# A change to a kernel

A Trainium2 kernel in raw Bass. Each change is traced through the code before it is run; then its result is given, and at the end why.

## The inputs

From the reference program:

~~~python
kernel_name = 'mk_dlrm_tower_d1_rec_r8_313ef2'
~~~

The reference program's inputs, by name, type and shape:

~~~text
r_dense_features: float32 [512, 128]
ids: int32 [512, 26]
tbl_0: float32 [1000, 128]
tbl_1: float32 [125000, 128]
tbl_2: float32 [1000, 128]
tbl_3: float32 [1250, 128]
tbl_4: float32 [1000, 128]
tbl_5: float32 [1250, 128]
tbl_6: float32 [1000, 128]
tbl_7: float32 [12500, 128]
tbl_8: float32 [12500, 128]
tbl_9: float32 [1250, 128]
tbl_10: float32 [1000, 128]
tbl_11: float32 [12500, 128]
tbl_12: float32 [1000, 128]
tbl_13: float32 [12500, 128]
tbl_14: float32 [1250, 128]
tbl_15: float32 [1000, 128]
tbl_16: float32 [1000, 128]
tbl_17: float32 [1000, 128]
tbl_18: float32 [1000, 128]
tbl_19: float32 [1000, 128]
tbl_20: float32 [12500, 128]
tbl_21: float32 [1000, 128]
tbl_22: float32 [12500, 128]
tbl_23: float32 [1000, 128]
tbl_24: float32 [1250, 128]
tbl_25: float32 [1250, 128]
W_top1: float32 [607, 512]
b_top1: float32 [512]
W_top2: float32 [512, 256]
b_top2: float32 [256]
W_top3: float32 [256, 1]
~~~

## The kernel

This version passes the check below. Lines that stand in the diff are not repeated here, as marked.

~~~python
import concourse.bass as bass
from concourse import mybir
from contextlib import ExitStack
P = 128
BATCH, D = 512, 128
TABLES = 26
TILES = BATCH // P
FEATURES = TABLES + 1
SLOTS = 32
H1, H2 = 512, 256
ONEHOT_TABLES = (0, 2, 4, 6, 10, 12)
GATHERED_TABLES = tuple(f for f in range(TABLES) if f not in ONEHOT_TABLES)
SLOT_TABLE = ONEHOT_TABLES + GATHERED_TABLES
N_ONEHOT, N_GATHERED = len(ONEHOT_TABLES), len(GATHERED_TABLES)
TABLE_ROWS = 1024
ROW_BLOCKS = TABLE_ROWS // P
TURN = 4
TURNS = -(-N_GATHERED // TURN)
# ... lines 19 to 46 stand in the diff
    return "scalar"
def drains(step):
    upto = RING[: RING.index(step) + 1]
    return sum(drained_by(s) == drained_by(step) for s in upto)
def dlrm_tower(nc, dense, ids, ids_rows, tables, onehot_tables, w1_dense, w1_pairs, w2, w3, b1, b2,
               identity, row_numbers, row_pick, out):
    f32, f32r, f16, i32 = (mybir.dt.float32, mybir.dt.float32r, mybir.dt.float16, mybir.dt.int32)
    ALU = mybir.AluOpType
    ACT = mybir.ActivationFunctionType
    ctx = ExitStack()
    with ctx:
        def sb(name, shape, dt):
            return ctx.enter_context(nc.sbuf_tensor(name, shape, dt))
        def psum(name, shape):
            return ctx.enter_context(nc.psum_tensor(name, shape, f32))
        def sem(name):
            return ctx.enter_context(nc.semaphore(name))
        ids_sb = sb("ids_sb", [P, TILES, TABLES], i32)
        ids_int = sb("ids_int", [N_ONEHOT, BATCH], i32)
        ids_half = sb("ids_half", [N_ONEHOT, BATCH], f16)
# ... lines 67 to 103 stand in the diff
        cleared = sem("cleared")
        ids_half_ready = sem("ids_half_ready")
        hi_ready = sem("hi_ready")
        lo_ready = sem("lo_ready")
        onehot_ready = sem("onehot_ready")
        wd_ready = sem("wd_ready")
# ... lines 110 to 121 stand in the diff
        y_filled = sem("y_filled")
        y_ready = sem("y_ready")
        block = ctx.enter_context(nc.Block())
        def tile(t):
            return slice(t * P, (t + 1) * P)
        def turned(q):
# ... lines 128 to 182 stand in the diff
        def _(pe):
            def take_bank(step):
                n = RING.index(step)
                if n >= 2:
                    pe.wait_ge(drained[drained_by(RING[n - 2])], drains(RING[n - 2]))
                return ring[n % 2]
            for step in STEPS:
                kind = step[0]
                if kind == "dense":
                    bank = take_bank(step)
                    pe.wait_ge(dense_landed, 32)
                    for t in range(TILES):
                        last = nc.tensor.transpose(bank[:, tile(t)], dense_sb[:, t, :], ident[:])
                    last.then_inc(ring_filled, 1)
                elif kind == "ids":
                    i = step[1]
                    bank = take_bank(step)
                    if i == 0:
                        pe.wait_ge(ids_half_ready, 1)
                    nc.tensor.matmul(bank[:], pick[:, i, :], ids_half[:], start=True, stop=True).then_inc(ring_filled, 1)
# ... lines 203 to 212 stand in the diff
                elif kind == "turn":
                    _, t, q = step
                    bank = take_bank(step)
                    if q == 0 and t == 0:
# ... lines 217 to 267 stand in the diff
                        pe.wait_ge(y_ready, t)
                    for m in range(H2 // P):
                        for k in range(H1 // P):
# ... lines 271 to 277 stand in the diff
                    for k in range(H2 // P):
                        last = nc.tensor.matmul(y_ps, w3_sb[:, k:k + 1], h2[:, k, :],
                                                start=(k == 0), stop=(k == H2 // P - 1))
# ... lines 281 to 331 stand in the diff
                    if t >= 1:
                        act.wait_ge(y_filled, t)
# ... lines 334 to 340 stand in the diff
                                         y_ps.rearrange("p (s g) -> p s g", s=QUADS), ACT.Copy).then_inc(y_ready, 1)
# ... lines 342 to 394 stand in the diff
                    if t >= 1:
                        dve.wait_ge(y_filled, t)
                    for m in range(H2 // P):
                        last = nc.vector.tensor_scalar(h2[HIGH, m, :], h2_ps[HIGH, tile(m)], b2_sb[HIGH, m:m + 1], 0.0,
                                                       ALU.add, ALU.max)
                    last.then_inc(h2_vector, 1)
def layouts(inputs):
    import numpy as np
    def array(name):
        return np.ascontiguousarray(inputs[name])
    w1 = array("W_top1")
    w1_pairs = np.zeros((QUADS, SLOTS, K_TILES, H1), w1.dtype)
    feature = [0] + [1 + f for f in SLOT_TABLE]
    first = {}
    row = D
    for f in range(FEATURES):
        for g in range(f + 1, FEATURES):
            first[f, g] = row
            row += 1
    for c in range(1, FEATURES):
        for r in range(c):
            a, b = sorted((feature[r], feature[c]))
            w1_pairs[(c - 1) % QUADS, r, (c - 1) // QUADS] = w1[first[a, b]]
    onehot_tables = np.zeros((N_ONEHOT, TABLE_ROWS, D), w1.dtype)
    for i, f in enumerate(ONEHOT_TABLES):
        table = array(f"tbl_{f}")
        onehot_tables[i, :len(table)] = table
    ids = array("ids")
    out = {
# ... lines 424 to 432 stand in the diff
        "b2": np.ascontiguousarray(array("b_top2").reshape(H2 // P, P).T),
        "identity": np.eye(P, dtype=np.float32),
        "row_numbers": np.arange(TABLE_ROWS, dtype=np.float32).reshape(P, ROW_BLOCKS),
        "row_pick": np.repeat(np.eye(N_ONEHOT, dtype=np.float16)[:, :, None], P, axis=2),
    }
    for f in GATHERED_TABLES:
        out[f"tbl_{f}"] = array(f"tbl_{f}")
    return out
def kernel(**inputs):
    import numpy as np
    import concourse.bacc as bacc
    from concourse.bass_utils import run_bass_kernel_spmd
    nc = bacc.Bacc("TRN2", target_bir_lowering=False, num_devices=1)
    arrays, aps = {}, {}
    for name, a in layouts(inputs).items():
        arrays[f"in_{name}"] = a
        aps[name] = nc.dram_tensor(f"in_{name}", a.shape, mybir.dt.from_np(a.dtype), kind="ExternalInput").ap()
    out = nc.dram_tensor("out", (1, BATCH), mybir.dt.float32, kind="ExternalOutput").ap()
    tables = {f: aps.pop(f"tbl_{f}") for f in GATHERED_TABLES}
    dlrm_tower(nc, tables=tables, out=out, **aps)
    result = run_bass_kernel_spmd(nc, [arrays], core_ids=[0])
    return result.results[0]["out"].reshape(BATCH, 1)
~~~

## The check

Each version is built for the chip and then run in the instruction-level simulator with its race detector on. The run must end, and the outputs must be finite and agree with the reference within bounds. A version can fail by a data race, a semaphore race, a deadlock, NaN or inf, wrong values, a read of memory that it has not written, or a refusal by the build. The simulator fills memory that was never written with NaN and refuses most reads of bytes that still belong to an earlier tile. The race detector takes semaphore waits and drains, with what follows from them, as order. Queue order serves between TensorE's matmuls and transposes, except in the row-tile case below; on another engine it does not order a compute instruction's write after an earlier compute instruction's read, whatever the distance. It also counts as data races, when nothing orders them, two engines on one PSUM bank and 32-partition quadrant, reads included; two matmuls from different row tiles of one tiling mode into one bank and quadrant; and two Pool instructions in which different Q7 cores both read or both write the same 16 partitions, the cores being counted from each operand's start partition. A wait on an engine's compute instruction covers its earlier compute instructions. Most reads of SBUF or PSUM bytes last written under another tensor's name are refused, padding included.

## Change 1, to the kernel above

~~~diff
--- before.py
+++ after.py
@@ -19,28 +19,36 @@
 COLUMNS = FEATURES - 1
 LOW, HIGH = slice(0, 64), slice(64, 128)
 QUADS = 4
-GROUPS = P // QUADS // 2
+CHUNKS = 4
+GROUPS = P // QUADS // CHUNKS
 K_TILES = -(-COLUMNS // QUADS)
+PAIR_ROWS = COLUMNS
+GRAM_ROWS = (QUADS - 1) * SLOTS + PAIR_ROWS
 SPLIT_RING = 2
+WIDE = ROW_BLOCKS * D
+W_STAGES = -(-K_TILES * H1 // WIDE)
+STAGES = N_ONEHOT + W_STAGES + 1
 def columns_of(j):
     return len(range(j, COLUMNS, QUADS))
 def schedule():
-    steps = [("dense",), ("ids", 0)]
+    steps = [("ids", 0), ("dense",)]
     for i in range(N_ONEHOT):
         if i + 1 < N_ONEHOT:
             steps.append(("ids", i + 1))
         steps.append(("onehot", i))
+    steps += [("split_w", n) for n in range(W_STAGES + 1)]
     steps += [("turn", 0, q) for q in range(TURNS)]
     for t in range(TILES):
         ahead = [("turn", t + 1, q) for q in range(TURNS)] if t + 1 < TILES else []
-        for own in (("gram", t, 0), ("gram", t, 1), ("layer1", t), ("layer2", t), ("layer3", t)):
-            steps.append(own)
+        steps += [("gram", t, c) for c in range(CHUNKS)]
+        for own in (("layer1", t), ("turn_h1", t), ("layer2", t), ("layer3", t)):
             if ahead:
                 steps.append(ahead.pop(0))
+            steps.append(own)
         steps += ahead
     return steps
 STEPS = schedule()
-RING = [s for s in STEPS if s[0] in ("dense", "ids", "onehot", "turn")]
+RING = [s for s in STEPS if s[0] in ("dense", "ids", "onehot", "turn", "turn_h1")]
 def drained_by(step):
     if step[0] == "turn" and step[2] % 2 == 1:
         return "vector"
@@ -67,37 +75,40 @@
         pick = sb("pick", [N_ONEHOT, N_ONEHOT, P], f16)
         ident = sb("ident", [P, P], f32)
         row_no = sb("row_no", [P, ROW_BLOCKS], f32)
-        dense_sb = sb("dense_sb", [P, TILES, D], f32)
-        rows = sb("rows", [P, TILES, N_GATHERED, D], f32)
-        table_sb = sb("table_sb", [P, SPLIT_RING, ROW_BLOCKS, D], f32)
+        rows = sb("rows", [P, 2, N_GATHERED, D], f32)
+        staged = sb("staged", [P, SPLIT_RING, WIDE], f32)
         table_hi = sb("table_hi", [P, SPLIT_RING, ROW_BLOCKS, D], f32r)
         table_lo = sb("table_lo", [P, SPLIT_RING, ROW_BLOCKS, D], f32r)
         ids_bc = sb("ids_bc", [P, 2, BATCH], f16)
         onehot = sb("onehot", [P, 2, ROW_BLOCKS, BATCH], f32r)
         eT = sb("eT", [P, BATCH, SLOTS], f32)
         denseT = sb("denseT", [P, TILES, QUADS, P // QUADS], f32)
-        pairs = sb("pairs", [P, 2, K_TILES, QUADS, P // QUADS], f32)
-        wd2 = sb("wd2", [P, 2, H1], f32)
+        pairs = sb("pairs", [P, K_TILES, QUADS, P // QUADS], f32)
+        denseT_hi = sb("denseT_hi", [P, TILES, P], f32r)
+        denseT_lo = sb("denseT_lo", [P, TILES, P], f32r)
+        pairs_hi = sb("pairs_hi", [P, K_TILES, QUADS, P // QUADS], f32r)
+        pairs_lo = sb("pairs_lo", [P, K_TILES, QUADS, P // QUADS], f32r)
         wd = sb("wd", [P, H1], f32)
-        wp = sb("wp", [P, K_TILES, H1], f32)
+        w1_hi = sb("w1_hi", [P, K_TILES + 1, H1], f32r)
+        w1_lo = sb("w1_lo", [P, K_TILES + 1, H1], f32r)
         w2_sb = sb("w2_sb", [P, H1 // P, H2], f32)
         w3_sb = sb("w3_sb", [P, H2 // P], f32)
         b1_sb = sb("b1_sb", [P, H1 // P], f32)
         b2_sb = sb("b2_sb", [P, H2 // P], f32)
+        h1_rows = sb("h1_rows", [P, H1], f32)
+        dense_sb = h1_rows[:].rearrange("p (t d) -> p t d", t=TILES)
         h1 = sb("h1", [P, H1 // P, P], f32)
         h2 = sb("h2", [P, H2 // P, P], f32)
-        y = sb("y", [1, BATCH], f32)
+        y = ids_int[0:1, :].bitcast(f32)
         ring = [psum(f"ring{n}", [P, 512]) for n in range(2)]
-        gram = psum("gram", [P, GROUPS, P])
-        h1_ps = psum("h1_ps", [P, H1 // P, P])
+        gram = psum("gram", [P, 2, GROUPS, P])
+        h1_ps = psum("h1_ps", [P, H1])
         h2_ps = psum("h2_ps", [P, 512])
         y_ps = h2_ps[0:1, H2:H2 + P]
         ids_landed = sem("ids_landed")
         id_rows_landed = sem("id_rows_landed")
         dense_landed = sem("dense_landed")
-        table_landed = [sem(f"table_landed{n}") for n in range(SPLIT_RING)]
-        wd_landed = sem("wd_landed")
-        w1_landed = sem("w1_landed")
+        stage_landed = [sem(f"stage_landed{n}") for n in range(SPLIT_RING)]
         mlp_landed = sem("mlp_landed")
         rows_landed = [[sem(f"rows_landed{t}_{q}") for q in range(TURNS)] for t in range(TILES)]
         out_written = sem("out_written")
@@ -110,12 +121,14 @@
         ring_filled = sem("ring_filled")
         drained = {"scalar": sem("drained_scalar"), "vector": sem("drained_vector")}
         dense_copied = sem("dense_copied")
+        dense_lo_ready = sem("dense_lo_ready")
         gram_filled = sem("gram_filled")
         pairs_scalar = sem("pairs_scalar")
         pairs_vector = sem("pairs_vector")
+        pairs_hi_ready = sem("pairs_hi_ready")
+        pairs_lo_ready = sem("pairs_lo_ready")
         h1_filled = sem("h1_filled")
-        h1_scalar = sem("h1_scalar")
-        h1_vector = sem("h1_vector")
+        h1_copied = sem("h1_copied")
         h2_filled = sem("h2_filled")
         h2_scalar = sem("h2_scalar")
         h2_vector = sem("h2_vector")
@@ -128,55 +141,74 @@
             return range(q * TURN, min((q + 1) * TURN, N_GATHERED))
         def drain_target(step):
             if step[0] == "dense":
-                return eT[:, :, 0], BATCH
+                return eT[:, :, 0]
             if step[0] == "onehot":
-                return eT[:, :, 1 + step[1]], BATCH
+                return eT[:, :, 1 + step[1]]
             _, t, q = step
             slot = 1 + N_ONEHOT + q * TURN
             n = len(turned(q))
-            return eT[:, tile(t), slot:slot + n].rearrange("p b f -> p f b"), n * P
+            return eT[:, tile(t), slot:slot + n].rearrange("p b f -> p f b")
         def drain_source(step):
             bank = ring[RING.index(step) % 2]
             if step[0] == "turn":
                 n = len(turned(step[2]))
                 return bank[:, 0:n * P].rearrange("p (f b) -> p f b", f=n)
             return bank[:, 0:BATCH]
-        def pairs_parts(t, half, s, j):
+        def groups(c):
+            return slice(c * GROUPS, (c + 1) * GROUPS)
+        def pairs_parts(c, s, j):
             n = columns_of(j)
-            at = slice(half * GROUPS, (half + 1) * GROUPS)
             first = s * COLUMNS + j
-            src = gram[32 * s:32 * s + 32, :, first:first + QUADS * (n - 1) + 1:QUADS]
-            return (pairs[32 * j:32 * j + 32, t % 2, 0:n, s, at], src.rearrange("p g k -> p k g"))
+            src = gram[SLOTS * s:SLOTS * s + PAIR_ROWS, c % 2, :, first:first + QUADS * (n - 1) + 1:QUADS]
+            return pairs[SLOTS * j:SLOTS * j + PAIR_ROWS, 0:n, s, groups(c)], src.rearrange("p g k -> p k g")
+        def chunk_of(part, c):
+            return part[:, :, :, groups(c)]
+        def stage_parts(n):
+            slot = n % SPLIT_RING
+            if n < N_ONEHOT:
+                return (staged[:, slot].rearrange("p (k d) -> p k d", d=D), table_hi[:, slot], table_lo[:, slot])
+            if n == STAGES - 1:
+                return wd[:], w1_hi[:, K_TILES], w1_lo[:, K_TILES]
+            k = slice((n - N_ONEHOT) * (WIDE // H1), min((n - N_ONEHOT + 1) * (WIDE // H1), K_TILES))
+            size = k.stop - k.start
+            return (staged[:, slot, 0:size * H1].rearrange("p (k m) -> p k m", m=H1), w1_hi[:, k], w1_lo[:, k])
+        def stage_source(n):
+            if n < N_ONEHOT:
+                return onehot_tables[n]
+            if n == STAGES - 1:
+                return w1_dense
+            at = (n - N_ONEHOT) * WIDE
+            return w1_pairs[:, at:min(at + WIDE, K_TILES * H1)]
         @block.sync
         def _(sp):
             sp.dma_start(ids_sb[:], ids.rearrange("(t p) f -> p t f", p=P)).then_inc(ids_landed, 16)
             sp.dma_start(ids_int[:], ids_rows).then_inc(id_rows_landed, 16)
             sp.dma_start(pick[:], row_pick).then_inc(id_rows_landed, 16)
             sp.dma_start(row_no[:], row_numbers).then_inc(id_rows_landed, 16)
-            for i in range(min(SPLIT_RING, N_ONEHOT)):
-                sp.dma_start(table_sb[:, i], onehot_tables[i]).then_inc(table_landed[i], 16)
-                if i == 0:
-                    sp.dma_start(dense_sb[:], dense.rearrange("(t p) d -> p t d", p=P)).then_inc(dense_landed, 16)
+            for n in range(STAGES):
+                if n >= SPLIT_RING:
+                    sp.wait_ge(lo_ready, n - SPLIT_RING + 1)
+                source = stage_source(n)
+                sp.dma_start(staged[:, n % SPLIT_RING, 0:source.shape[1]], source).then_inc(stage_landed[n % SPLIT_RING], 16)
+                if n == 0:
+                    sp.dma_start(dense_sb, dense.rearrange("(t p) d -> p t d", p=P)).then_inc(dense_landed, 16)
                     sp.dma_start(ident[:], identity).then_inc(dense_landed, 16)
-            sp.dma_start(wd2[:], w1_dense).then_inc(wd_landed, 16)
-            for i in range(SPLIT_RING, N_ONEHOT):
-                sp.wait_ge(lo_ready, i - SPLIT_RING + 1)
-                sp.dma_start(table_sb[:, i % SPLIT_RING], onehot_tables[i]).then_inc(table_landed[i % SPLIT_RING], 16)
-            sp.dma_start(wp[:], w1_pairs).then_inc(w1_landed, 16)
             sp.dma_start(w2_sb[:], w2).then_inc(mlp_landed, 16)
             sp.dma_start(w3_sb[:], w3).then_inc(mlp_landed, 16)
             sp.dma_start(b1_sb[:], b1).then_inc(mlp_landed, 16)
             sp.dma_start(b2_sb[:], b2).then_inc(mlp_landed, 16)
             sp.wait_ge(y_ready, TILES)
-            sp.dma_start(out, y[:]).then_inc(out_written, 16)
+            sp.dma_start(out, y).then_inc(out_written, 16)
             sp.wait_ge(out_written, 16)
         @block.gpsimd
         def _(pool):
             pool.wait_ge(ids_landed, 16)
             for t in range(TILES):
                 for g, f in enumerate(GATHERED_TABLES):
+                    if t >= 2 and g % TURN == 0:
+                        pool.wait_ge(ring_filled, RING.index(("turn", t - 2, g // TURN)) + 1)
                     nc.gpsimd.indirect_dma_start(
-                        rows[:, t, g, :], None, tables[f],
+                        rows[:, t % 2, g, :], None, tables[f],
                         bass.IndirectOffsetOnAxis(ap=ids_sb[:, t, f:f + 1], axis=0),
                     ).then_inc(rows_landed[t][g // TURN], 16)
         @block.tensor
@@ -203,10 +235,11 @@
                 elif kind == "onehot":
                     i = step[1]
                     bank = take_bank(step)
-                    pe.wait_ge(lo_ready, i + 1)
-                    for k in range(ROW_BLOCKS):
-                        pe.wait_ge(onehot_ready, i * ROW_BLOCKS + k + 1)
-                        for n, part in enumerate((table_hi, table_lo)):
+                    for n, (part, ready) in enumerate(((table_hi, hi_ready), (table_lo, lo_ready))):
+                        pe.wait_ge(ready, i + 1)
+                        for k in range(ROW_BLOCKS):
+                            if n == 0:
+                                pe.wait_ge(onehot_ready, i * ROW_BLOCKS + k + 1)
                             last = nc.tensor.matmul(bank[:], part[:, i % SPLIT_RING, k, :], onehot[:, i % 2, k, :],
                                                     start=(k == 0 and n == 0), stop=(k == ROW_BLOCKS - 1 and n == 1))
                     last.then_inc(ring_filled, 1)
@@ -217,51 +250,55 @@
                         pe.wait_ge(dense_landed, 32)
                     pe.wait_ge(rows_landed[t][q], 16 * len(turned(q)))
                     for n, g in enumerate(turned(q)):
-                        last = nc.tensor.transpose(bank[:, n * P:(n + 1) * P], rows[:, t, g, :], ident[:])
+                        last = nc.tensor.transpose(bank[:, n * P:(n + 1) * P], rows[:, t % 2, g, :], ident[:])
                     last.then_inc(ring_filled, 1)
                 elif kind == "gram":
-                    _, t, half = step
-                    if half == 0:
+                    _, t, c = step
+                    if c == 0:
                         pe.wait_ge(cleared, 2)
                         for who in ("scalar", "vector"):
-                            mine = [s for s in RING if drained_by(s) == who and not (s[0] == "turn" and s[1] > t)]
-                            pe.wait_ge(drained[who], drains(mine[-1]))
-                    chunk = 2 * t + half
-                    if chunk >= 1:
-                        pe.wait_ge(pairs_scalar, chunk)
-                        pe.wait_ge(pairs_vector, chunk)
+                            slots = [s for s in RING if s[0] in ("dense", "onehot") or s[:2] == ("turn", t)]
+                            pe.wait_ge(drained[who], max(drains(s) for s in slots if drained_by(s) == who))
+                    chunk = CHUNKS * t + c
+                    if chunk >= 2:
+                        pe.wait_ge(pairs_scalar, chunk - 1)
+                        pe.wait_ge(pairs_vector, chunk - 1)
                     for g in range(GROUPS):
-                        b = t * P + (half * GROUPS + g) * QUADS
+                        b = t * P + (c * GROUPS + g) * QUADS
                         last = nc.tensor.matmul(
-                            gram[:, g, 0:QUADS * COLUMNS],
-                            eT[:, b:b + QUADS, :].rearrange("p b f -> p (b f)"),
+                            gram[0:GRAM_ROWS, c % 2, g, 0:QUADS * COLUMNS],
+                            eT[:, b:b + QUADS, :].rearrange("p b f -> p (b f)")[:, 0:GRAM_ROWS],
                             eT[:, b:b + QUADS, 1:FEATURES], start=True, stop=True)
                     last.then_inc(gram_filled, 1)
                 elif kind == "layer1":
                     t = step[1]
                     if t == 0:
-                        pe.wait_ge(w1_landed, 16)
-                        pe.wait_ge(wd_ready, 1)
-                        pe.wait_ge(dense_copied, 1)
-                    pe.wait_ge(pairs_scalar, 2 * t + 2)
-                    pe.wait_ge(pairs_vector, 2 * t + 2)
-                    if t >= 1:
-                        pe.wait_ge(h1_scalar, t)
-                        pe.wait_ge(h1_vector, t)
+                        pe.wait_ge(lo_ready, STAGES)
+                        pe.wait_ge(dense_lo_ready, 1)
+                    else:
+                        pe.wait_ge(h1_copied, t)
+                    pe.wait_ge(pairs_lo_ready, CHUNKS * (t + 1))
+                    k_tiles = [(denseT_hi[:, t], denseT_lo[:, t])]
+                    k_tiles += [(pairs_hi[:, k].rearrange("p s g -> p (s g)"), pairs_lo[:, k].rearrange("p s g -> p (s g)"))
+                                for k in range(K_TILES)]
+                    for n, (high, low) in enumerate(k_tiles):
+                        k = (n - 1) % (K_TILES + 1)
+                        nc.tensor.matmul(h1_ps[:], high, w1_hi[:, k], start=(n == 0), stop=False)
+                        nc.tensor.matmul(h1_ps[:], high, w1_lo[:, k], start=False, stop=False)
+                        last = nc.tensor.matmul(h1_ps[:], low, w1_hi[:, k], start=False, stop=(n == K_TILES))
+                    last.then_inc(h1_filled, 1)
+                elif kind == "turn_h1":
+                    t = step[1]
+                    bank = take_bank(step)
+                    pe.wait_ge(h1_copied, t + 1)
                     for m in range(H1 // P):
-                        nc.tensor.matmul(h1_ps[:, m, :], wd[:, tile(m)], denseT[:, t].rearrange("p s g -> p (s g)"),
-                                         start=True, stop=False)
-                        for k in range(K_TILES):
-                            last = nc.tensor.matmul(h1_ps[:, m, :], wp[:, k, tile(m)],
-                                                    pairs[:, t % 2, k].rearrange("p s g -> p (s g)"),
-                                                    start=False, stop=(k == K_TILES - 1))
-                    last.then_inc(h1_filled, 1)
+                        last = nc.tensor.transpose(bank[:, tile(m)], h1_rows[:, tile(m)], ident[:])
+                    last.then_inc(ring_filled, 1)
                 elif kind == "layer2":
                     t = step[1]
                     if t == 0:
                         pe.wait_ge(mlp_landed, 64)
-                    pe.wait_ge(h1_scalar, t + 1)
-                    pe.wait_ge(h1_vector, t + 1)
+                    pe.wait_ge(drained["scalar"], drains(("turn_h1", t)))
                     if t >= 1:
                         pe.wait_ge(h2_scalar, t)
                         pe.wait_ge(h2_vector, t)
@@ -271,7 +308,7 @@
                             last = nc.tensor.matmul(h2_ps[:, tile(m)], w2_sb[:, k, tile(m)], h1[:, k, :],
                                                     start=(k == 0), stop=(k == H1 // P - 1))
                     last.then_inc(h2_filled, 1)
-                else:
+                elif kind == "layer3":
                     t = step[1]
                     pe.wait_ge(h2_scalar, t + 1)
                     pe.wait_ge(h2_vector, t + 1)
@@ -281,51 +318,67 @@
                     last.then_inc(y_filled, 1)
         @block.scalar
         def _(act):
-            def split_high(i):
-                act.wait_ge(table_landed[i % SPLIT_RING], 16 * (i // SPLIT_RING + 1))
-                if i >= SPLIT_RING:
-                    act.wait_ge(ring_filled, RING.index(("onehot", i - SPLIT_RING)) + 1)
-                nc.scalar.activation(table_hi[:, i % SPLIT_RING], table_sb[:, i % SPLIT_RING], ACT.Copy).then_inc(hi_ready, 1)
+            def split_high(n):
+                if n == STAGES - 1:
+                    act.wait_ge(wd_ready, 1)
+                else:
+                    act.wait_ge(stage_landed[n % SPLIT_RING], 16 * (n // SPLIT_RING + 1))
+                if SPLIT_RING <= n < N_ONEHOT:
+                    act.wait_ge(ring_filled, RING.index(("onehot", n - SPLIT_RING)) + 1)
+                whole, high, _ = stage_parts(n)
+                nc.scalar.activation(high, whole, ACT.Copy).then_inc(hi_ready, 1)
             for step in STEPS:
                 kind = step[0]
-                if kind in ("dense", "ids", "onehot", "turn"):
-                    if drained_by(step) != "scalar":
-                        continue
-                    if kind == "ids":
-                        split_high(step[1])
+                if kind == "ids":
+                    i = step[1]
                     act.wait_ge(ring_filled, RING.index(step) + 1)
-                    if kind == "ids":
-                        i = step[1]
-                        if i >= 2:
-                            act.wait_ge(onehot_ready, (i - 1) * ROW_BLOCKS)
-                        nc.scalar.activation(ids_bc[:, i % 2, :], drain_source(step), ACT.Copy).then_inc(drained["scalar"], 1)
-                    elif kind == "dense":
-                        nc.scalar.activation(
-                            denseT[:], drain_source(step).rearrange("p (t g s) -> p t s g", t=TILES, s=QUADS),
-                            ACT.Copy).then_inc(dense_copied, 1)
-                    if kind != "ids":
-                        to, _ = drain_target(step)
-                        nc.scalar.activation(to, drain_source(step), ACT.Copy).then_inc(drained["scalar"], 1)
+                    if i >= 2:
+                        act.wait_ge(onehot_ready, (i - 1) * ROW_BLOCKS)
+                    nc.scalar.activation(ids_bc[:, i % 2, :], drain_source(step), ACT.Copy).then_inc(drained["scalar"], 1)
+                    split_high(i)
+                elif kind == "split_w":
+                    split_high(N_ONEHOT + step[1])
+                elif kind == "dense":
+                    act.wait_ge(ring_filled, RING.index(step) + 1)
+                    nc.scalar.activation(
+                        denseT[:], drain_source(step).rearrange("p (t g s) -> p t s g", t=TILES, s=QUADS),
+                        ACT.Copy).then_inc(dense_copied, 1)
+                    nc.scalar.activation(drain_target(step), drain_source(step), ACT.Copy).then_inc(drained["scalar"], 1)
+                    act.wait_ge(dense_copied, 1)
+                    nc.scalar.activation(denseT_hi[:], denseT[:].rearrange("p t s g -> p t (s g)"),
+                                         ACT.Copy).then_inc(dense_copied, 1)
+                elif kind in ("onehot", "turn") and drained_by(step) == "scalar":
+                    act.wait_ge(ring_filled, RING.index(step) + 1)
+                    nc.scalar.activation(drain_target(step), drain_source(step), ACT.Copy).then_inc(drained["scalar"], 1)
                 elif kind == "gram":
-                    _, t, half = step
-                    act.wait_ge(gram_filled, 2 * t + half + 1)
-                    if half == 0 and t >= 2:
-                        act.wait_ge(h1_filled, t - 1)
+                    _, t, c = step
+                    chunk = CHUNKS * t + c
+                    act.wait_ge(gram_filled, chunk + 1)
+                    if t >= 1 and c == 0:
+                        act.wait_ge(pairs_lo_ready, CHUNKS * t)
+                    if chunk == 0:
+                        act.wait_ge(cleared, 2)
                     for s in (0, 1):
                         for j in range(QUADS):
-                            to, of = pairs_parts(t, half, s, j)
+                            to, of = pairs_parts(c, s, j)
                             last = nc.scalar.activation(to, of, ACT.Copy)
                     last.then_inc(pairs_scalar, 1)
-                elif kind == "layer1":
+                    act.wait_ge(pairs_scalar, chunk + 1)
+                    act.wait_ge(pairs_vector, chunk + 1)
+                    if t >= 1 and c == 0:
+                        act.wait_ge(h1_filled, t)
+                    nc.scalar.activation(chunk_of(pairs_hi, c), chunk_of(pairs, c), ACT.Copy).then_inc(pairs_hi_ready, 1)
+                elif kind == "turn_h1":
                     t = step[1]
                     if t == 0:
                         act.wait_ge(mlp_landed, 64)
                     else:
                         act.wait_ge(h2_filled, t)
-                    act.wait_ge(h1_filled, t + 1)
+                    act.wait_ge(ring_filled, RING.index(step) + 1)
                     for m in range(H1 // P):
-                        last = nc.scalar.activation(h1[LOW, m, :], h1_ps[LOW, m, :], ACT.Relu, bias=b1_sb[LOW, m:m + 1])
-                    last.then_inc(h1_scalar, 1)
+                        last = nc.scalar.activation(h1[:, m, :], ring[RING.index(step) % 2][:, tile(m)], ACT.Relu,
+                                                    bias=b1_sb[:, m:m + 1])
+                    last.then_inc(drained["scalar"], 1)
                 elif kind == "layer2":
                     t = step[1]
                     act.wait_ge(h2_filled, t + 1)
@@ -334,7 +387,7 @@
                     for m in range(H2 // P):
                         last = nc.scalar.activation(h2[LOW, m, :], h2_ps[LOW, tile(m)], ACT.Relu, bias=b2_sb[LOW, m:m + 1])
                     last.then_inc(h2_scalar, 1)
-                else:
+                elif kind == "layer3":
                     t = step[1]
                     act.wait_ge(y_filled, t + 1)
                     nc.scalar.activation(y[:, tile(t)].rearrange("p (g s) -> p s g", s=QUADS),
@@ -342,53 +395,63 @@
         @block.vector
         def _(dve):
             nc.vector.memset(eT[:, :, FEATURES:SLOTS], 0.0).then_inc(cleared, 1)
-            nc.vector.memset(pairs[64:128, :, K_TILES - 1], 0.0).then_inc(cleared, 1)
+            nc.vector.memset(pairs[:], 0.0).then_inc(cleared, 1)
             dve.wait_ge(id_rows_landed, 48)
             nc.vector.tensor_copy(ids_half[:], ids_int[:]).then_inc(ids_half_ready, 1)
+            def split_low(n):
+                if n == STAGES - 1:
+                    dve.wait_ge(stage_landed[n % SPLIT_RING], 16 * (n // SPLIT_RING + 1))
+                    nc.vector.tensor_tensor(wd[:], staged[:, n % SPLIT_RING, 0:H1], staged[:, n % SPLIT_RING, H1:2 * H1],
+                                            ALU.add).then_inc(wd_ready, 1)
+                dve.wait_ge(hi_ready, n + 1)
+                if SPLIT_RING <= n < N_ONEHOT:
+                    dve.wait_ge(ring_filled, RING.index(("onehot", n - SPLIT_RING)) + 1)
+                whole, high, low = stage_parts(n)
+                nc.vector.tensor_tensor(low, whole, high.bitcast(f32), ALU.subtract).then_inc(lo_ready, 1)
             for step in STEPS:
                 kind = step[0]
                 if kind == "ids":
                     i = step[1]
-                    slot = i % SPLIT_RING
-                    dve.wait_ge(hi_ready, i + 1)
-                    if i >= SPLIT_RING:
-                        dve.wait_ge(ring_filled, RING.index(("onehot", i - SPLIT_RING)) + 1)
-                    nc.vector.tensor_tensor(table_lo[:, slot], table_sb[:, slot], table_hi[:, slot].bitcast(f32),
-                                            ALU.subtract).then_inc(lo_ready, 1)
                     dve.wait_ge(drained["scalar"], drains(step))
                     if i >= 2:
                         dve.wait_ge(ring_filled, RING.index(("onehot", i - 2)) + 1)
                     for k in range(ROW_BLOCKS):
                         nc.vector.tensor_scalar(onehot[:, i % 2, k, :], ids_bc[:, i % 2, :], row_no[:, k:k + 1], None,
                                                 ALU.is_equal).then_inc(onehot_ready, 1)
+                    split_low(i)
+                elif kind == "split_w":
+                    split_low(N_ONEHOT + step[1])
+                    if step[1] == 0:
+                        dve.wait_ge(dense_copied, 2)
+                        nc.vector.tensor_tensor(denseT_lo[:], denseT[:].rearrange("p t s g -> p t (s g)"),
+                                                denseT_hi[:].bitcast(f32), ALU.subtract).then_inc(dense_lo_ready, 1)
                 elif kind == "turn" and drained_by(step) == "vector":
                     dve.wait_ge(ring_filled, RING.index(step) + 1)
-                    to, _ = drain_target(step)
-                    nc.vector.tensor_copy(to, drain_source(step)).then_inc(drained["vector"], 1)
+                    nc.vector.tensor_copy(drain_target(step), drain_source(step)).then_inc(drained["vector"], 1)
                 elif kind == "gram":
-                    _, t, half = step
-                    if t == 0 and half == 0:
-                        dve.wait_ge(wd_landed, 16)
-                        nc.vector.tensor_tensor(wd[:], wd2[:, 0], wd2[:, 1], ALU.add).then_inc(wd_ready, 1)
-                    dve.wait_ge(gram_filled, 2 * t + half + 1)
-                    if half == 0 and t >= 2:
-                        dve.wait_ge(h1_filled, t - 1)
+                    _, t, c = step
+                    chunk = CHUNKS * t + c
+                    dve.wait_ge(gram_filled, chunk + 1)
+                    if t >= 1 and c == 0:
+                        dve.wait_ge(pairs_lo_ready, CHUNKS * t)
+                    if chunk == 0:
+                        dve.wait_ge(cleared, 2)
                     for s in (2, 3):
                         for j in range(QUADS):
-                            to, of = pairs_parts(t, half, s, j)
+                            to, of = pairs_parts(c, s, j)
                             last = nc.vector.tensor_copy(to, of)
                     last.then_inc(pairs_vector, 1)
+                    dve.wait_ge(pairs_hi_ready, chunk + 1)
+                    if t >= 1 and c == 0:
+                        dve.wait_ge(h1_filled, t)
+                    nc.vector.tensor_tensor(chunk_of(pairs_lo, c), chunk_of(pairs, c), chunk_of(pairs_hi, c).bitcast(f32),
+                                            ALU.subtract).then_inc(pairs_lo_ready, 1)
                 elif kind == "layer1":
                     t = step[1]
-                    if t == 0:
-                        dve.wait_ge(mlp_landed, 64)
-                    else:
-                        dve.wait_ge(h2_filled, t)
                     dve.wait_ge(h1_filled, t + 1)
-                    for m in range(H1 // P):
-                        last = nc.vector.tensor_scalar(h1[HIGH, m, :], h1_ps[HIGH, m, :], b1_sb[HIGH, m:m + 1], 0.0,
-                                                       ALU.add, ALU.max)
-                    last.then_inc(h1_vector, 1)
+                    if t >= 1:
+                        dve.wait_ge(ring_filled, RING.index(("turn_h1", t - 1)) + 1)
+                    nc.vector.tensor_copy(h1_rows[:], h1_ps[:]).then_inc(h1_copied, 1)
                 elif kind == "layer2":
                     t = step[1]
                     dve.wait_ge(h2_filled, t + 1)
@@ -424,9 +487,9 @@
         "dense": array("r_dense_features"),
         "ids": ids,
         "ids_rows": np.ascontiguousarray(ids.T[list(ONEHOT_TABLES)]),
-        "onehot_tables": onehot_tables.reshape(N_ONEHOT, P, ROW_BLOCKS, D),
-        "w1_dense": np.ascontiguousarray(np.stack([w1[:D], w1[row:row + D]], axis=1)),
-        "w1_pairs": w1_pairs.reshape(P, K_TILES, H1),
+        "onehot_tables": onehot_tables.reshape(N_ONEHOT, P, WIDE),
+        "w1_dense": np.concatenate([w1[:D], w1[row:row + D]], axis=1),
+        "w1_pairs": w1_pairs.reshape(P, K_TILES * H1),
         "w2": np.ascontiguousarray(array("W_top2").reshape(H1 // P, P, H2).transpose(1, 0, 2)),
         "w3": np.ascontiguousarray(array("W_top3").reshape(H2 // P, P).T),
         "b1": np.ascontiguousarray(array("b_top1").reshape(H1 // P, P).T),
~~~

### Trace

**1. Inventory of the diff, in order.**
- Constants: CHUNKS=4, so GROUPS = 128/4/4 = 8. K_TILES=7, GRAM_ROWS = 3·32+26 = 122, WIDE = 1024, W_STAGES = ceil(3584/1024) = 4, STAGES = 11.
- Schedule: ids 0 moves ahead of dense, `split_w` 0..4 and `turn_h1` are new, and gram has four chunks. `turn_h1` joins RING.
- Buffers: `rows` has 2 slots; `staged` replaces `table_sb`, `wd2` and `wp`; hi/lo copies of denseT, pairs and W1 appear. `dense_sb` is a view of `h1_rows`, and `y` is a view of `ids_int`. `gram` becomes [P,2,8,128] and `h1_ps` [P,512].
- Semaphores: `stage_landed`, `dense_lo_ready`, `pairs_hi_ready`, `pairs_lo_ready` and `h1_copied` are new.
- Helpers, SP stage loop, Pool slot reuse, PE onehot order, gram, layer 1 and `turn_h1`; ACT and DVE splits; host layouts.

**2. Space.** SBUF bytes per partition:
- ids_sb 416, ids_int 2048, ids_half 1024, pick 1536, ident 512, row_no 32: 5568.
- rows 20480, staged 8192, table_hi/lo 16384, ids_bc 2048, onehot 32768, eT 65536: 150976.
- denseT 2048, pairs 3584, denseT_hi/lo 4096, pairs_hi/lo 7168, wd 2048: 169920.
- w1_hi/lo 32768, w2 4096, w3/b1/b2 32, h1_rows 2048, h1 2048, h2 1024: 211936.

The limit is 224−16 = about 208 KiB, so about 900 bytes remain. The same sum for the passing version is 212448, so the total falls. PSUM: ring 2 banks, gram 8192 B = 4, h1_ps 1, h2_ps 1, which makes exactly 8.

**3. Ring order.** ids0=0, dense=1, ids1=2, onehot0=3, and so on to ids5=10, onehot4=11, onehot5=12, turn(0,0..4)=13..17, turn(1,0)=18, turn(1,1)=19, turn_h1(0)=20, turn(1,2..4)=21..23; turn_h1(3)=36. Does PE ids1 hang? `take_bank` wants scalar drains(ids0)=1, and ACT gives it before `split_high(0)`. Onehot0 wants dense drained (2); ACT's `dense` step needs only ring_filled 2. turn(1,3)=22 wants turn_h1(0) drained, which needs ring_filled 21 and mlp_landed; SP reaches the mlp loads after lo_ready 9, long before.

**4. Stage ring.** SP stage n waits `lo_ready, n - SPLIT_RING + 1`. Stage 2 waits 1, stage 6 waits 5, stage 10 waits 9. `lo_ready` n+1 implies `hi_ready` n+1, so both readers of the slot are done, and two DMAs never share a `stage_landed` in flight. Stage 10 on slot 0 is the sixth there: 16·(10//2+1)=96, a match. Stage 9 loads columns 3072:3584, and `stage_parts` reads k 6:7, 512 columns; no unwritten byte is read. The table_hi slot is rewritten at n=2 after ring_filled 4 (PE's read), and stage_landed 32 carries DVE's read of it.
For n=10, DVE writes `wd`, ACT waits wd_ready 1, DVE waits hi_ready 11 and then reads its own `wd`: ordered through ACT.

**5. Onehot order.** Does splitting hi before lo starve PE? DVE issues eight compares for ids i and then `split_low(i)`, matching PE's waits. Only the first matmul has start=True. ACT rewrites ids_bc slot 0 for i=2 after onehot_ready 8; DVE rewrites onehot slot 0 after ring_filled 4.

**6. Dense.** ACT writes denseT (dense_copied 1), drains to eT, waits 1, writes denseT_hi (2). DVE waits 2 before the subtraction. The scalar drain comes after the denseT read of the bank, so the bank's release covers both reads. Shapes are [P,4,128] on all sides.

**7. Gathers.** For t=2, Pool waits ring_filled index(turn(0,q))+1 before overwriting slot 0; PE had waited on those rows_landed. Turn(0,q) does not depend on tile 2, so no cycle forms.

**8. Gram.** Matmul g writes gram[0:122, c%2, g, 0:104], 512-byte pitch, inside one bank. Chunk ≥2 waits pairs_scalar and pairs_vector ≥ chunk−1, freeing chunk−2, the same bank pair; CHUNKS is even, so parity survives tile changes. Do ACT and DVE meet in a bank quadrant? ACT reads from partitions 0 and 32, DVE from 64 and 96: separate quadrants. Are unwritten PSUM rows read? s=3 reads 96..121, all written. The eT zero slots 27..31 are behind `cleared` 2, and the `slots` filter covers dense, onehots and turn(t): turn(t,4) on scalar, turn(t,3) on vector.

**9. pairs.** Rows 26..31 of each block and k=6 for j=2,3 are never copied; `memset(pairs[:], 0.0)` writes them, and both copiers wait cleared 2 at chunk 0. Weights in those places are zeros from `w1_pairs`. ACT reads its own copies after pairs_scalar chunk+1, and DVE's after pairs_vector. At tile t, c=0, both writers wait pairs_lo_ready 4t: that closes DVE's reads and, through pairs_hi_ready, ACT's hi read. This matters because queue order does not cover a write after a read there. pairs_hi and pairs_lo are rewritten after h1_filled t, PE's reads of them. Chunks 1..3 come later on the same queues.

**10. Layer 1.** k = (n−1)%8: n=0 gives 7 (dense weights), n=1..7 give 0..6. Stationary is [128,128], moving [128,512], both f32r written as f32r, output one bank. hi·hi+hi·lo+lo·hi omits only lo·lo. lo_ready 11, dense_lo_ready 1 and pairs_lo_ready 4(t+1) cover all operands. h1_copied t frees h1_ps. Batch order (s g) agrees between denseT and pairs, and y undoes it.

**11. turn_h1.** DVE's h1_rows write at t=0 falls on dense_sb bytes; h1_filled 1 follows PE's dense transposes. At t≥1 it also waits ring_filled of turn_h1(t−1). ACT's h1 write waits h2_filled t. The bias is b1 by partition and m, matching the transposed layout.

**12. Removed waits.** DVE no longer waits mlp_landed, yet layer 2 reads b2_sb on HIGH. Its `h2_filled, t + 1` wait comes from PE, which waited mlp_landed 64: closed. PE's separate w1_landed and wd_ready waits are replaced by lo_ready STAGES.

**13. y over ids_int.** ACT writes row 0 after y_filled. DVE's read of ids_int preceded ids_half_ready, which PE waited on. The tensor's name is the same, and the output DMA waits y_ready 4, with all four tiles written.

**14. Operand forms.** `chunk_of` has three free dimensions (7,4,8) with k and s mergeable (pitch 128 = 4·32); both tensor inputs start at partition 0, in one quadrant. Narrow PSUM writes do not occur. Pool touches no PSUM.

**15. Weighing.** No open fault remains. The riskiest new access is the reuse of the single `pairs` buffer across tiles, closed by `act.wait_ge(pairs_lo_ready, CHUNKS * t)` and its DVE twin. Next is the tight SBUF total, which is below the passing one. The forecast is a pass.

Verdict before the run: it passes the check (chance of passing: 91 in 100).

### Result

The version passed the check.

## Why change 1 passed

A near version deadlocked:

~~~text
DeadlockException: Deadlock detected!
simulate(): machine quiescent with 10 timeline(s) still parked — deadlock:
  Core 0: PE waits for ACT, ACT waits for PE.
  Core 0: PE is stuck at I-520 (EventSemaphore, just before kernel.py:316): h2_scalar (Sem146) is 0 and must be >= 1. ACT I-1147 (Activation, kernel.py:388) would add 1, but comes 52 instructions after I-1081, where ACT is stuck; 3 more instructions would add to it.
  Core 0: ACT is stuck at I-1081 (Activation, kernel.py:352): ring_filled (Sem133) is 13 and must be >= 14. PE I-545 (Matmult, kernel.py:253) would add 1, but comes 19 instructions after I-520, where PE is stuck; 23 more instructions would add to it.
[cut]
~~~

From that version to this one:

~~~diff
--- before.py
+++ after.py
@@ -309,5 +309,5 @@
                                                     start=(k == 0), stop=(k == H1 // P - 1))
                     last.then_inc(h2_filled, 1)
-                else:
+                elif kind == "layer3":
                     t = step[1]
                     pe.wait_ge(h2_scalar, t + 1)
~~~

The place most likely to break is the meeting of the new `("split_w", n)` steps with PE's branch chain. `schedule()` puts five of them after the last onehot and before `("turn", 0, 0)`. PE has no work for them. Its line `elif kind == "layer3":` makes them fall through with nothing issued.

The near version keeps `else:` there, so PE takes `("split_w", 0)` for layer 3 with `t = 0` and runs `pe.wait_ge(h2_scalar, t + 1)`. The message shows this: `h2_scalar` is 0 and must be >= 1. By then RING entries 0 to 12 are filled, so `ring_filled` is 13. ACT handles the split steps properly and then waits for entry 13, `("turn", 0, 0)`, which is 14. PE would fill it only after the wait at which it is stuck, and ACT would raise `h2_scalar` only in layer 2, behind its own. That is the cycle.

The deciding rule comes from the code: a bare `else` takes every kind not named above it. In the kernel before change 1 the only kind left over was layer3, so the same `else:` was safe. The wait cycle does not depend on the simulator, so a chip would be expected to hang too; not run.

The trace in hindsight. The forecast was right. The recount gives 211936 bytes of SBUF with about 900 left, 212448 for the earlier kernel, 8 PSUM banks, `turn_h1(0)` at 20 and `turn_h1(3)` at 36.

Step 3 came nearest to the deciding point: it walked the ring for hangs but passed over what PE does at the five `split_w` steps between entries 12 and 13. Step 1 names `split_w`, yet no step mentions the change from `else:` to `elif kind == "layer3":`. The pass therefore rested on closures of other risks, which hold. The result settles the doubts on the tight SBUF total, the `pairs` reuse and `y` over `ids_int` for the build and simulator only.

To carry over. When a change adds a step kind to a schedule that several engines walk, follow that kind through each engine's branch chain, and check that no bare `else` catches it on an engine that should do nothing.
